# A change to a kernel

A Trainium2 kernel in raw Bass. Each change is traced through the code before it is run; then its result is given, and at the end why.

## The inputs

From the reference program:

~~~python
kernel_name = 'mk_xattn_ffn_d1_seqx_r4_076a68'
~~~

The reference program's inputs, by name, type and shape:

~~~text
x: float32 [4, 512, 1024]
ctx_4096: float32 [4, 64, 1024]
L0_xattn_Wq: float32 [1536, 1024]
L0_xattn_Wk: float32 [384, 1024]
L0_xattn_Wv: float32 [384, 1024]
L0_xattn_Wo: float32 [1024, 1536]
L0_ffn_gate_w: float32 [1024, 8]
L0_ffn_up_w: float32 [1024, 2048]
L0_ffn_down_w: float32 [2048, 1024]
L0_ffn_fc1_w: float32 [1024, 512]
L0_ffn_fc2_w: float32 [512, 1024]
L0_ffn_expert_w: float32 [512, 512]
L0_ffn_ln_gamma: float32 [1024]
L0_ffn_ln_beta: float32 [1024]
~~~

## The kernel

This version passes the check below. Parts that the changes do not touch are left out, as marked.

~~~python
import concourse.bass as bass
from concourse import mybir
from collections import namedtuple
from contextlib import ExitStack
def xattn_ffn_kernel(nc, x, xt, ctx, wqkv, wo, gate_w, up_w, down_w, fc1_w, fc2_w, expert_w, gamma, beta, out):
    f32 = mybir.dt.float32
    f32r = mybir.dt.float32r
    ALU = mybir.AluOpType
    ACT = mybir.ActivationFunctionType
    AX = mybir.AxisListType
    P = 128
    B, S, D = x.shape
    C = ctx.shape[2] // B
    T = S + C
    HD = 96
    E = wo.shape[0]
    H = E // HD
    KVE = (wqkv.shape[0] * P - E) // 2
# ... lines 19 to 25 left out
    DK = D // P
    ST = S // P
    NT = T // P + 1
    QC, KC = E // P, KVE // P
    FC, LC = F // P, L // P
    NB = S
    assert D == 1024 and S == 512 and C == 64 and NT == 5 and KC == 3 and QC == 12 and G == 4
    def dram(name, shape):
        return nc.dram_tensor(name, shape, f32, kind="Internal").ap()
    q_d = [dram(f"q_{h}_scratch", (B * E, S)) for h in ("hi", "lo")]
    k_d = [dram(f"k_{h}_scratch", (B * KVE, NT * P)) for h in ("hi", "lo")]
    v_d = [dram(f"v_{h}_scratch", (B * KV * T, HD)) for h in ("hi", "lo")]
    r_d = nc.dram_tensor("recip_scratch", (B * E // HD * S,), f32, kind="Internal").ap()
    o_d = dram("o_scratch", (B * E, S))
# ... lines 40 to 47 stand in the diff
    x_r = x.rearrange("b s d -> (b s) d")
    out_r = out.rearrange("b s d -> (b s) d")
    es = ExitStack()
    with es:
        SLOT = 2 * D
        PLAIN = [(i * D, D) for i in range(45)] + [(i * D, SLOT) for i in range(2, 40, 2)] + [(i * D, 4 * D) for i in (4, 8, 36, 40)]
        PLAIN += [(45 * D // 2, D), (45184, D), (46080, 96)]
        pieces = {}
        for first, n in PLAIN:
            with ExitStack() as at:
                if first:
                    at.enter_context(nc.sbuf_tensor(f"before_{first}_{n}", [P, first], f32))
                pieces[first, n] = at.enter_context(nc.sbuf_tensor(f"plain_{first}_{n}", [P, n], f32))
        MM = es.enter_context(nc.sbuf_tensor("operands", [P, 22 * SLOT + 1152], f32r))
        SF = es.enter_context(nc.sbuf_tensor("staging", [P, 10 * D], f32))
# ... lines 63 to 67 left out
        def plain(a, n):
            first, size = min((at for at in PLAIN if at[0] <= a and a + n <= sum(at)), key=lambda at: at[1])
            return pieces[first, size][:, a - first:a - first + n]
# ... lines 71 to 90 left out
        def sem(name, credit=0):
            s = es.enter_context(nc.semaphore(name))
            credits[name] = (s, credit)
            return s
# ... lines 95 to 97 left out
        def past(s, v):
            s, base = s if isinstance(s, Later) else (s, 0)
            return s, base + v + credits[s.name][1]
# ... lines 101 to 109 left out
        def norm_z(tag, xn, last_free, first=(6, 7), tiles=False):
# ... lines 111 to 126 left out
            def load(e, src, b):
                e.wait_ge(*past(zl if tiles else zt, b * DK))
                e.sem_inc(idle, 1)
                e.dma_start(xn, src[bass.ds(b * S, S), :].rearrange("(p t) d -> p t d" if tiles else "(t p) d -> p t d", p=P)).then_inc(ld, 16)
            def load_tile(e, src, t):
                e.dma_start(xn[:, t, :], src[t * P:(t + 1) * P, :]).then_inc(ld_t[t], 16)
# ... lines 133 to 177 left out
            def act_center(e, t):
                e.wait_ge(*past(cp, 1))
                e.activation(xn[:, t, :], xn[:, t, :], ACT.Identity, bias=nmean[:, t:t + 1]).then_inc(cx, 1)
            def act_scale(e, t):
                e.wait_ge(*past(ch, LN_CHAIN))
                e.wait_ge(*past(cx, (t + 1) // 2))
                e.activation(xn[:, t, :], xn[:, t, :], ACT.Copy, scale=rstd[:, t:t + 1]).then_inc(zn, 1)
            def act_sqrt(e, b, to=rt):
                e.wait_ge(*past(ch, b * LN_CHAIN + 14))
                e.activation(to, rec, ACT.Sqrt).then_inc(sq, 1)
# ... lines 188 to 271 left out
        def raw_low_done(e, n):
            if n < NF and n in BY_DVE:
                e.wait_ge(*past(w_lod, BY_DVE.index(n) + 1))
            else:
                e.wait_ge(*past(w_lop, BY_POOL.index(n) + 1 if n < NF else len(BY_POOL) + n - NF + 1))
        def raw_load(e, n):
# ... lines 278 to 281 left out
            src = ctx.rearrange("p k s -> p (k s)") if c == "ctx" else wqkv[c]
            e.dma_start(raw_half(n), src[:, h * NB:(h + 1) * NB]).then_inc(r_ld[ring(n)], 16)
# ... lines 284 to 414 left out
        def a_moments_out(e, b):
# ... lines 416 to 419 left out
            for q, src in enumerate((mean, rstd)):
                e.dma_start(m_d[q * S:(q + 1) * S].rearrange("(p t) -> p t", t=ST), src).then_inc(a_ms, 16)
# ... lines 422 to 535 left out
        def a_store(e, b, n):
            r = n % RS
            e.wait_ge(*past(a_ev, b * A_EV + n + 1))
            for i in range(2):
                if n < KC:
                    dst, src = k_d[i][bass.ds(b * KVE + n * P, P), 0:S], raw(stage[r][i])
                elif n < NQK:
                    dst, src = q_d[i][bass.ds(b * E + (n - KC) * P, P), :], raw(stage[r][i])
                else:
                    t = n - NQK
                    dst = v_rows[i][bass.ds(b * KV, KV), t * P:(t + 1) * P, :].rearrange("h s d -> s h d")
                    src = raw(stage[r][i][:, 0:KVE]).rearrange("p (h d) -> p h d", d=HD)
                e.dma_start(dst, src).then_inc(a_st[r], 16)
# ... lines 549 to 593 left out
        NH = NG * G
# ... lines 595 to 656 left out
        def b_load_vc(e, g, p):
            for i, to in ((0, vp[p][0][0:C]), (0, vp[p][0][C:P]), (1, vp[p][1][0:C])):
                e.dma_start(raw(to[:, ST, 0:HD]), v_d[i][bass.ds(g * T + S, C), :]).then_inc(b_vc[p], 16)
# ... lines 660 to 907 left out
        def b_act(e):
# ... lines 909 to 948 left out
            def wo_high(i, q, h):
                e.wait_ge(*past(wo_ld, (i * 2 + q) * 16 + 16))
                e.activation(wo_part(i, q, h * NB), wo_raw[:, h * NB:(h + 1) * NB], ACT.Copy).then_inc(wo_hi, 1)
# ... lines 952 to 1060 left out
        CU = QC // 4
# ... lines 1062 to 1069 left out
        cc_st = sem("c_stored")
        XB_MOVES = 2 * ST + 2
        bet_l, cc_xb, cc_xs = sem("c_beta_loaded"), sem("c_x1_beta"), sem("c_x1_beta_stored")
        def xb_tiles(n):
            at = 7 if n < XB_MOVES else 3
            return SF[:, at * D:(at + 1) * D], SF[:, (at + 1) * D:(at + 2) * D]
        def xb_add(e, n):
            e.wait_ge(*past(bet_l, 16 if n < XB_MOVES else 32))
            e.wait_ge(*past(cc_x1, n + 1))
            e.wait_ge(*past(cc_xs, 16 * n))
            beta_row, to = xb_tiles(n)
            e.tensor_tensor(to, XR, beta_row, ALU.add).then_inc(cc_xb, 1)
# ... lines 1082 to 1119 stand in the diff
                ins.then_inc(z_ch, 1)
                if last:
                    e.wait_ge(*past(z_ch, n[0]))
            e.wait_ge(*past(z_ld, 16 * j + 16))
            for t in range(nt):
                for h in range(2):
                    link(e.bn_stats(stats[:, t, h, :], xn[:, t, h * NB:(h + 1) * NB]), (t, h) == (nt - 1, 1))
            for t in range(nt):
                link(e.bn_aggr(mv[:, t, :], stats[:, t, :, :]), t == nt - 1)
            link(e.tensor_scalar(ve[:, 0:nt], mv[:, 0:nt, 1], EPS, None, ALU.add))
            link(e.reciprocal(rec[:, 0:nt], ve[:, 0:nt]))
            e.wait_ge(*past(z_sq, j + 1))
            link(e.tensor_tensor(nt1[:, 0:nt], rt[:, 0:nt], ve[:, 0:nt], ALU.mult))
            link(e.tensor_tensor(nt1[:, 0:nt], nt1[:, 0:nt], rt[:, 0:nt], ALU.mult))
            link(e.tensor_scalar(nt1[:, 0:nt], nt1[:, 0:nt], -0.5, 1.5, ALU.mult, ALU.add))
            link(e.tensor_tensor(rstd[:, 0:nt], nt1[:, 0:nt], rt[:, 0:nt], ALU.mult))
            assert n[0] == sum(Z_LINKS[:j + 1])
            for t in range(nt):
# ... lines 1138 to 1179 stand in the diff
        exT = [mmf(Z0 + i * LC * L, LC * L) for i in range(2)]
        f2 = [[mmf(Z0 + 2 * LC * L + (2 * r + i) * LC * FQ, LC * FQ) for i in range(2)] for r in range(2)]
        ex_raw = SF[:, 0:LC * L]
        f2_raw = [SF[:, 2 * D:3 * D], SF[:, 3 * D:4 * D]]
        f_out = SF[:, 4 * D:5 * D]
        f_xld, f_xhi, f_xlo = (sem(f"fold_expert_{n}") for n in ("loaded", "hi", "lo"))
        f_ld = [sem(f"fold_fc2_loaded{r}") for r in range(2)]
        f_hi, f_lo, f_mm = (sem(f"fold_{n}") for n in ("fc2_hi", "fc2_lo", "product"))
# ... lines 1188 to 1200 left out
        def f_product(e, i):
# ... lines 1202 to 1211 left out
            m.then_inc(f_mm, 1)
# ... lines 1213 to 1215 left out
        def f_fc2_hi(e, i):
            e.wait_ge(*past(f_ld[i % 2], 16 * (i // 2) + 16))
            if i > 1:
                e.wait_ge(*past(f_mm, i - 1))
            e.activation(f2[i % 2][0], f2_raw[i % 2], ACT.Copy).then_inc(f_hi, 1)
        def f_evac(e, i):
            e.wait_ge(*past(f_mm, i + 1))
# ... lines 1223 to 1230 left out
        def c_load_unit(e, b, t, u):
# ... lines 1232 to 1234 left out
            src = o_d[bass.ds(b * E + u * CU * P, CU * P), t * P:(t + 1) * P]
            e.dma_start(raw(cu[u][1]), src.rearrange("(c p) s -> p c s", p=P)).then_inc(cc_ld[u], 16)
# ... lines 1237 to 1246 left out
        def c_load_x(e, n):
            e.dma_start(XR, x_r[bass.ds(n * P, P), :]).then_inc(cc_xl, 16)
        LAST_C = B * ST - 1
        def c_sp_eng(e):
            def tiles(b, t0):
# ... lines 1252 to 1256 left out
                for t in range(t0, ST):
# ... lines 1258 to 1260 left out
                    e.wait_ge(*past(cc_x1, n))
                    e.sem_inc(idle, 1)
# ... lines 1263 to 1270 stand in the diff
                    if b == FB:
                        f_load(e, t)
                        if t:
                            f_store(e, t - 1)
                    if b == FB + 1 and t == 0:
                        f_store(e, NQ - 1)
# ... lines 1277 to 1283 left out
            e.dma_start(x1_d[(B * ST - 1) * P:B * ST * P, :], XR).then_inc(cc_st, 16)
# ... lines 1285 to 1293 left out
        def c_act(e):
            for n in range(B * ST):
# ... lines 1296 to 1331 stand in the diff
            u, c = k // CU, k % CU
            if c == 0:
                e.wait_ge(*past(cc_lo, n * 4 + u + 1))
            wh, wl = slot_hi(WO0 + k), slot_lo(WO0 + k)
            for h in range(2):
                hs = slice(h * NB, (h + 1) * NB)
                m = parts3(e, PS[:, c_bank0(n) + h, :], cu[u][0][:, c, :], cu[u][1][:, c, :],
                           wh[:, hs], wl[:, hs], k == 0, k == QC - 1)
# ... lines 1340 to 1350 left out
        def c_dve(e):
            def tile(n):
# ... lines 1353 to 1358 stand in the diff
                    if t == 0:
                        f_expert_lo(e)
                    f_fc2_lo(e, t)
# ... lines 1362 to 1390 stand in the diff
        NF5 = (FC + LC) // 4
        NIT = 2 * NF5
        NP = len(ORDER)
# ... lines 1394 to 1397 left out
        def weights_of(it):
            return sum(first <= it for first in FIRST_STEP) - 1
        def last_step(g):
            return FIRST_STEP[g + 1] - 1 if g + 1 < NW else NIT - 1
        Z_AT = {1: 4096, 5: 8192, 6: 36864, 2: 20480, 7: 12288, 3: 26624, 4: 32768}
# ... lines 1403 to 1408 left out
        zF = {p: plain(Z_AT[p] + SLOT, SLOT) for p in ORDER}
        wF = {p: plain(W_AT[p] + D, D) for p in ORDER}
        B12 = SF[:, D:3 * D]
        B22 = plain(Z_AT[5], SLOT)
# ... lines 1413 to 1422 left out
        za_ld = {p: later(a_ld_t[i], 16) for i, p in enumerate((1, 2, 3))}
        zb_ld = {n: later(b_row[i], 64 * NH // 2) for i, n in enumerate(("b12", "b22"))}
        zs_s, zh_s = sem("z_sums"), sem("z_operands_hi")
        zlo_v, zlo_g = sem("z_operands_lo_by_dve"), sem("z_operands_lo_by_pool")
        wa_ld = {1: later(a_st[0], 32 * B * a_uses(A_EV)[0]), 2: later(a_st[1], 32 * B * a_uses(A_EV)[1]), 4: later(a_ld_t[3], 16)}
        wb_ld = sem("w_a21_a22_staged")
        ws_s, wh_s = sem("w_sums"), sem("w_operands_hi")
        wlo_v, wlo_g = sem("w_operands_lo_by_dve"), sem("w_operands_lo_by_pool")
        d_mm = sem("d_products", NP)
# ... lines 1432 to 1435 left out
        d_gw, d_gm, d_gl, d_gt = (sem(f"d_gate_{n}") for n in ("weights", "product", "staged", "turned"))
        d_gc, d_rst, d_rld = sem("d_gate_chain"), sem("d_gate_stored"), sem("d_gate_spread")
        GW = mmf(45056, DK * 2 * NE).rearrange("p (k e) -> p k e", k=DK)
# ... lines 1439 to 1447 stand in the diff
        def scaled(it):
            return it in GATED
        def squares(it, part):
            order = ("11", "12") if scaled(it) else ("11", "22", "12", "21")
            return sum(2 if scaled(i) else 4 for i in range(it)) + order.index(part) + 1
        def h_ready(it, part):
            if scaled(it) and part in ("22", "21"):
                return past(d_wt, 2 * GATED.index(it) + (1 if part == "22" else 2))
            return past(d_sq, squares(it, part))
        def slot_bank(n):
            return 2 * ((n + 2) % 4)
        def slot_free(e, n):
            if n < 0:
                if n >= -2:
                    e.wait_ge(*past(cc_x1, B * ST + n + 1))
                else:
                    e.wait_ge(*past(f_ev, NQ))
                return
            it, p = n // NP, ORDER[n % NP]
            if p == 1:
                e.wait_ge(*past(d_s1, it + 1))
            else:
                e.wait_ge(*summed(it, {5: "u+p5", 6: "u", 2: "c11", 7: "c22", 3: "c12", 4: "c21"}[p]))
# ... lines 1471 to 1477 stand in the diff
            if g > 0:
                e.wait_ge(*after_product(last_step(g - 1), p))
            elif p in (7, 6, 2, 3, 4):
                unit = {7: 1, 6: 2, 2: 3, 3: 4, 4: 4}[p]
                e.wait_ge(*past(cc_use, LAST_C * 4 + unit))
        def wait_z_slot(e, q, p):
            if q > 0:
                e.wait_ge(*after_product(NF5 * q - 1, p))
# ... lines 1486 to 1541 stand in the diff
            e.wait_ge(*past(d_gw, 16))
            e.tensor_copy(GW[:, :, 0:NE], graw).then_inc(d_gw, 1)
            e.wait_ge(*past(d_gw, 17))
            e.tensor_tensor(GW[:, :, NE:2 * NE], graw, raw(GW[:, :, 0:NE]), ALU.subtract).then_inc(d_gw, 1)
# ... lines 1546 to 1552 stand in the diff
                e.tensor_tensor(zL[p][:, hs], zF[p][:, hs], raw(zH[p][:, hs]), ALU.subtract).then_inc(zlo_g, 1)
        def w_src(g, q):
            f, h = 2 * CHUNKS[FIRST_STEP[g]] + 2 * NF5 * (q // 2), q % 2
            w = up_w[f:f + 2] if f < FC else fc1_w[f - FC:f - FC + 2]
            return w[:, :, h * NB:(h + 1) * NB].rearrange("c p n -> p c n")
# ... lines 1558 to 1560 left out
        def w_stage(e, g):
            if g:
                e.wait_ge(*past(ws_s, 4 * g - 1))
            for to, q in ((A21, 2), (A22, 3)):
                e.dma_start(to.rearrange("p (c n) -> p c n", c=2), w_src(g, q)).then_inc(wb_ld, 16)
        def w_sum_op(e, g, p):
            to = wF[p]
# ... lines 1568 to 1571 left out
            elif p == 6:
                e.wait_ge(*past(wa_ld[1], 16 * g + 16))
                e.wait_ge(*past(ws_s, 4 * g + 1))
# ... lines 1575 to 1577 left out
            else:
                e.wait_ge(*past(wa_ld[2], 16 * g + 16))
                e.wait_ge(*past(ws_s, 4 * g + 2))
                m = e.tensor_tensor(to, wF[2], wF[6], ALU.subtract)
            m.then_inc(ws_s, 1)
        def w_hi_op(e, g, p):
            if p in (1, 2, 4):
                e.wait_ge(*past(wa_ld[p], 16 * g + 16))
            else:
                e.wait_ge(*past(ws_s, 4 * g + W_SUMS.index(p) + 1))
            e.activation(wH[p], wF[p], ACT.Copy).then_inc(wh_s, 1)
        def w_lo_op(e, g, p):
            e.wait_ge(*past(wh_s, NP * g + W_HI.index(p) + 1))
# ... lines 1591 to 1598 stand in the diff
                w_load_op(e, 0, 1)
# ... lines 1600 to 1611 stand in the diff
            w_load_op(e, 0, 2)
            z_load_op(e, 0, 3)
            w_load_op(e, 0, 4)
        def h_store(e, it, i):
            m, q, f = STORED_AS[i], it // NF5, 2 * CHUNKS[it]
            e.dma_start(hm_d[m - 1][q * P:(q + 1) * P, f * S:(f + 2) * S], OUT[i]).then_inc(d_os[i].sem, 16)
        def d_sp_eng(e):
            def gates_spread(b):
# ... lines 1620 to 1622 left out
                if b >= 2:
                    e.wait_ge(*h_ready(max(it for it in GATED if it < NF5), "21"))
# ... lines 1625 to 1630 left out
            for it in range(NIT):
                q, dc, g = it // NF5, it % NF5, weights_of(it)
                prepare = it + 1 in FIRST_STEP
                if it and it in FIRST_STEP:
                    w_load_op(e, g, 4)
# ... lines 1636 to 1650 stand in the diff
                    w_load_op(e, g + 1, 1)
                if it == NF5 - 1:
# ... lines 1653 to 1658 left out
                if it == NF5 - 1:
# ... lines 1660 to 1685 stand in the diff
                    z_load_op(e, 1, 2)
                if it == NIT - 1:
                    e_first_loads(e)
                e.wait_ge(*h_ready(it, "11"))
# ... lines 1690 to 1695 stand in the diff
                    z_load_op(e, 1, 3)
# ... lines 1697 to 1701 left out
        def d_pe(e):
# ... lines 1703 to 1722 left out
            for it in range(NIT):
                q, dc = it // NF5, it % NF5
                for s, p in enumerate(ORDER):
                    if dc == 0:
                        z_done(e, q, p)
                    if it in FIRST_STEP:
# ... lines 1729 to 1746 stand in the diff
                n = squares(it, part)
                e.wait_ge(*summed(it, "c" + part))
# ... lines 1749 to 1760 stand in the diff
                q, g = it // NF5, weights_of(it)
# ... lines 1762 to 1764 left out
                if it == NF5:
                    z_hi(e, 1, 3)
                e.wait_ge(*after_product(it, 1))
                if it == 0:
                    e.wait_ge(*past(cc_xb, B * ST))
# ... lines 1770 to 1780 left out
                if it == NF5 - 1:
                    z_hi(e, 1, 1)
# ... lines 1783 to 1787 left out
                    w_hi_op(e, g + 1, 6)
# ... lines 1789 to 1796 stand in the diff
                if it == NF5 - 1:
                    z_hi(e, 1, 6)
# ... lines 1799 to 1805 left out
                if it == NF5 - 1:
                    z_hi(e, 1, 5)
                    z_hi(e, 1, 7)
                    z_hi(e, 1, 2)
                if end:
# ... lines 1811 to 1816 stand in the diff
        def d_dve(e):
            def gate_out(b):
                e.wait_ge(*past(d_gm, b + 1))
                e.wait_ge(*past(d_gt, b))
                for t in range(ST):
                    m = e.tensor_copy(gT[t], PS[0:2 * NE, gate_bank(NF5 * (b // 2) + b % 2), t * P:(t + 1) * P])
                m.then_inc(d_gl, 1)
            def gate_chain(b):
                n = [0]
                def link(ins):
                    n[0] += 1
# ... lines 1828 to 1834 stand in the diff
                    link(e.max(gtop[:, t, :], g8[:, t, :]))
                link(e.tensor_tensor(rw[:, b * ST:(b + 1) * ST], gtop[:, :, 0], gtop[:, :, 1], ALU.add))
                assert n[0] == GC
            def weighted(it, h, r):
                e.wait_ge(*past(d_rld, 16 * (2 * (it // NF5) + 2)))
                for c in range(2):
                    half = h[:, c * NB:(c + 1) * NB].rearrange("m (t p) -> m t p", t=ST)
                    m = e.tensor_tensor(half, half, RW_T[r], ALU.mult)
                m.then_inc(d_wt, 1)
            def u_sums(it):
# ... lines 1845 to 1848 left out
                if it == 0:
                    e.wait_ge(*past(cc_xs, 16 * B * ST))
                    e.wait_ge(*past(cc_st, 16 * B * ST))
# ... lines 1852 to 1878 left out
            def add(it, n, to, a, b, op):
# ... lines 1880 to 1883 left out
                e.tensor_tensor(to, a, b, op).then_inc(d_hs, 1)
# ... lines 1885 to 1896 left out
            for it in range(NIT):
                q, dc, g = it // NF5, it % NF5, weights_of(it)
# ... lines 1899 to 1901 left out
                if dc in (1, 2):
                    gate_out(2 * q + dc - 1)
# ... lines 1904 to 1925 stand in the diff
                if end:
                    for j in range(NPAIR):
                        e_weights_lo(e, 0, j)
# ... lines 1929 to 1942 stand in the diff
                    w_sum_op(e, g + 1, 7)
                    w_lo_op(e, g + 1, 1)
                if it == NF5 - 1:
# ... lines 1946 to 1951 stand in the diff
                    w_lo_op(e, g + 1, 6)
                    w_lo_op(e, g + 1, 2)
                    w_lo_op(e, g + 1, 7)
            h21(NIT - 1)
# ... lines 1956 to 1965 stand in the diff
                if it and it in FIRST_STEP:
# ... lines 1967 to 1973 stand in the diff
        PASSES = [2, 4, 1, 3, 6, 5, 7]
# ... lines 1975 to 1978 left out
        EU = NPAIR
# ... lines 1980 to 2029 left out
        def e_weights_add(e, s, j):
            if PASSES[s] in SECOND_OF:
                m = staged_before(s) * NPAIR + j
                to = w_plain(s, j)
                e.wait_ge(*past(ew_ld[j], 16 * s + 16))
                e.wait_ge(*past(ew_sg[m % 3], 16 * (m // 3) + 16))
                e.tensor_tensor(to, to, stg[m % 3], ALU.subtract if PASSES[s] in (4, 3) else ALU.add).then_inc(ew_ad, 1)
# ... lines 2037 to 2044 left out
        def e_unit_load(e, n):
# ... lines 2046 to 2050 left out
            if u == 0 and pr % ST == 0:
                e.wait_ge(*past(d_os[i], 16 * NF5 * (pr // ST + 1)))
            q, t = pr // ST, pr % ST
            src = hm_d[PASSES[s] - 1][q * P:(q + 1) * P, u * EU * S:(u + 1) * EU * S].rearrange("p (c t n) -> p t c n", c=EU, t=ST)[:, t]
            e.dma_start(raw(eu[n % NU][1]).rearrange("p (c n) -> p c n", c=EU), src).then_inc(e_ld[n % NU].sem, 16)
# ... lines 2056 to 2094 left out
        def e_sp_eng(e):
            for g in range(NPR * NPASS):
                s, pr = g // NPR, g % NPR
                if s + 1 < NPASS:
                    for j in PREP.get(pr, ()):
                        if s == 0 and j == 0:
                            e.wait_ge(*past(zs_s, 8))
                            e.wait_ge(*past(ws_s, 4 * NW))
# ... lines 2103 to 2108 left out
                if s == 2 and pr == 4:
                    e.wait_ge(*past(cc_xs, 16 * B * ST))
# ... lines 2111 to 2139 left out
        def e_act(e):
            def sums(g):
# ... lines 2142 to 2145 left out
                if PASSES[s] == 2:
                    if g == 0:
                        e.wait_ge(*past(ws_s, 4 * NW))
# ... lines 2149 to 2180 left out
        def e_dve(e):
            def norm(i):
                y, _ = ln_tile(i)
# ... lines 2184 to 2262 left out
        def _(e):
# ... lines 2264 to 2273 left out
        def _(e):
# ... lines 2275 to 2288 left out
        def _(e):
# ... lines 2290 to 2296 left out
        def _(e):
# ... lines 2298 to 2304 left out
        def _(e):
# ... lines 2306 to 2347 left out
~~~

## The check

Each version is built for the chip and then run in the instruction-level simulator with its race detector on. The run must end, and the outputs must be finite and agree with the reference within bounds. A version can fail by a data race, a semaphore race, a deadlock, NaN or inf, wrong values, a read of memory that it has not written, or a refusal by the build. The simulator fills memory that was never written with NaN and refuses most reads of bytes that still belong to an earlier tile.

## Change 1, to the kernel above

~~~diff
--- before.py
+++ after.py
@@ -40,8 +40,7 @@
     x1_d = dram("x1_scratch", (B * S, D))
     hm_d = [dram(f"h_operand{m}_scratch", (B // 2 * P, (F + L) // 2 // P * S)) for m in range(1, 8)]
     w_d = dram("fold_scratch", (L, D))
-    z_d = dram("z_scratch", (B * S, D))
-    zt_d = dram("z_turned_scratch", (B * P, D // P * S))
+    zt_d = dram("z_turned_scratch", (B * 32, 32 * S))
     xb_d = dram("x1_beta_scratch", (B * S, D))
     rw_d = nc.dram_tensor("route_scratch", (B * S,), f32, kind="Internal").ap()
     m_d = nc.dram_tensor("moments_scratch", (2 * S,), f32, kind="Internal").ap()
@@ -1082,38 +1081,26 @@
         def xb_store(e, n):
             e.wait_ge(*past(cc_xb, n + 1))
             e.dma_start(xb_d[n * P:(n + 1) * P, :], xb_tiles(n)[1]).then_inc(cc_xs, 16)
-        Z_JOBS = [(0, (0, 1, 2, 3)), (1, (0, 1, 2, 3)), (2, (0, 1, 2, 3)), (3, (0, 1)), (3, (2, 3))]
-        Z_LINKS = [3 * len(ts) + 6 for _, ts in Z_JOBS]
-        ZT0, ZT_RING = 36864, 45184
-        z_ld, z_ch, z_sq, z_dn = sem("z_x1_loaded"), sem("z_chain"), sem("z_sqrt"), sem("z_normalized")
-        z_st, z_tn = sem("z_stored"), sem("z_turned")
-        z_bk = [sem(f"z_blocks_loaded{h}") for h in range(2)]
-        z_tw = sem("z_turned_stored")
-        z_tr = [sem(f"z_turned_part_stored{r}", 16) for r in range(2)]
-        TURNED_WHOLE = 2 * DK
-        turned_whole = plain(ZT0, DK * S)
+        Z_JOBS = [(2 * i, 2 * i + 1) for i in range(6)] + [(12 + i,) for i in range(4)]
+        Z_EARLY = 6
+        Z_LINKS = [3 * len(ts) + 6 for ts in Z_JOBS]
+        Z_TURNS = [2 * len(ts) for ts in Z_JOBS]
+        z_ld, z_ch, z_sq, z_dn, z_tn = (sem(f"z_{n}") for n in ("x1_loaded", "chain", "sqrt", "normalized", "turned"))
+        z_tr = [sem(f"z_turned_stored{r}") for r in range(3)]
         def z_rows(j):
-            b, ts = Z_JOBS[j]
-            to = (plain(2 * SLOT, 2 * SLOT), plain(4 * SLOT, 2 * SLOT), SF[:, 6 * D:10 * D])[j] if j < 3 else SF[:, D:3 * D]
+            to = (plain(8 * D, SLOT), plain(10 * D, SLOT))[j % 2] if j < Z_EARLY else SF[:, D:2 * D]
             return to.rearrange("p (t d) -> p t d", d=D)
-        def z_blocks(hb):
-            b, h = hb // 2, hb % 2
-            to = plain((2 + 2 * b) * SLOT + h * SLOT, SLOT) if b < 2 else SF[:, D:3 * D]
-            return to.rearrange("p (k s) -> p k s", s=S)
-        def z_turned(n):
-            if n < TURNED_WHOLE:
-                return turned_whole[:, n % DK * S:(n % DK + 1) * S]
-            return plain(ZT_RING + n % 2 * S, S)
+        def z_turned(j):
+            to = (plain((4 if j < 4 else 36) * D, SLOT), plain((6 if j < 4 else 38) * D, SLOT))[j % 2] if j < Z_EARLY else SF[:, 2 * D:3 * D]
+            return to.rearrange("p (t d) -> p t d", d=D)
         def z_load(e, j):
-            b, ts = Z_JOBS[j]
-            e.wait_ge(*past(cc_st, 16 * (b * ST + ts[-1] + 1)))
-            if j == 2:
-                e.wait_ge(*past(cc_xb, XB_MOVES))
-                e.wait_ge(*past(cc_xs, 16 * XB_MOVES))
-            src = x1_d[(b * ST + ts[0]) * P:(b * ST + ts[-1] + 1) * P, :]
-            e.dma_start(z_rows(j), src.rearrange("(t p) d -> p t d", p=P)).then_inc(z_ld, 16)
+            ts = Z_JOBS[j]
+            e.wait_ge(*past(cc_st, 16 * (ts[-1] + 1)))
+            if j >= 2:
+                e.wait_ge(*past(z_tn, sum(Z_TURNS[:j - 1] if j < Z_EARLY else Z_TURNS[:j])))
+            e.dma_start(z_rows(j), x1_d[ts[0] * P:(ts[-1] + 1) * P, :].rearrange("(t p) d -> p t d", p=P)).then_inc(z_ld, 16)
         def z_norm(e, j):
-            xn, nt = z_rows(j), len(Z_JOBS[j][1])
+            xn, nt = z_rows(j), len(Z_JOBS[j])
             n = [sum(Z_LINKS[:j])]
             def link(ins, last=True):
                 n[0] += 1
@@ -1138,42 +1125,29 @@
                 m = e.tensor_scalar(xn[:, t, :], xn[:, t, :], mv[:, t, 0:1], rstd[:, t:t + 1], ALU.subtract, ALU.mult)
             m.then_inc(z_dn, 1)
         def z_root(e, j):
-            nt = len(Z_JOBS[j][1])
+            nt = len(Z_JOBS[j])
             e.wait_ge(*past(z_ch, sum(Z_LINKS[:j]) + 3 * nt + 2))
             e.activation(rt[:, 0:nt], rec[:, 0:nt], ACT.Sqrt).then_inc(z_sq, 1)
+        def z_turn(e, j):
+            e.wait_ge(*past(z_dn, j + 1))
+            z_stored(e, j - 2 if j < Z_EARLY else j - 1)
+            for t in range(len(Z_JOBS[j])):
+                for h in range(2):
+                    hs = slice(h * NB, (h + 1) * NB)
+                    e.transpose(z_turned(j)[:, t, hs], z_rows(j)[:, t, hs]).then_inc(z_tn, 1)
+        def z_stored(e, j):
+            if j >= Z_EARLY:
+                e.wait_ge(*past(z_tr[2], 64 * (j - Z_EARLY + 1)))
+            elif j >= 0:
+                e.wait_ge(*past(z_tr[j % 2], 128 * (j // 2 + 1)))
         def z_out(e, j):
-            b, ts = Z_JOBS[j]
-            e.wait_ge(*past(z_dn, j + 1))
-            to = z_d[(b * ST + ts[0]) * P:(b * ST + ts[-1] + 1) * P, :]
-            e.dma_start(to.rearrange("(t p) d -> p t d", p=P), z_rows(j)).then_inc(z_st, 16)
-        def z_blocks_in(e, hb):
-            b, h = hb // 2, hb % 2
-            e.wait_ge(*past(z_st, 16 * (b + 1 if b < 3 else len(Z_JOBS))))
-            if b >= 2:
-                e.wait_ge(*past(z_tn, 4 * hb))
-            rows = z_d[b * S:(b + 1) * S, :].rearrange("(u i) (k g j) -> k g i u j", i=32, g=4, j=32)
-            for i in range(4):
-                for g in range(4):
-                    e.dma_start(z_blocks(hb)[32 * g:32 * g + 32, i, :].rearrange("p (u j) -> p u j", j=32),
-                                rows[4 * h + i, g]).then_inc(z_bk[h], 16)
-        def z_turn(e, hb, i):
-            n = 4 * hb + i
-            if i == 0:
-                e.wait_ge(*past(z_bk[hb % 2], 256 * (hb // 2 + 1)))
-            if n == 0:
-                e.wait_ge(*past(f_mm, NQ))
-            if n == DK:
-                e.wait_ge(*past(z_tw, 16))
-            if n >= TURNED_WHOLE:
-                e.wait_ge(*past(z_tr[n % 2], 16 * ((n - TURNED_WHOLE) // 2)))
-            e.transpose(z_turned(n), z_blocks(hb)[:, i, :]).then_inc(z_tn, 1)
-        def z_turned_out(e, b):
-            e.wait_ge(*past(z_tn, DK * (b + 1)))
-            e.dma_start(zt_d[b * P:(b + 1) * P, :], turned_whole).then_inc(z_tw, 16)
-        def z_part_out(e, n):
-            b, k = n // DK, n % DK
-            e.wait_ge(*past(z_tn, n + 1))
-            e.dma_start(zt_d[b * P:(b + 1) * P, k * S:(k + 1) * S], z_turned(n)).then_inc(z_tr[n % 2], 16)
+            e.wait_ge(*past(z_tn, sum(Z_TURNS[:j + 1])))
+            for t, n in enumerate(Z_JOBS[j]):
+                b, s0 = n // ST, n % ST * P
+                to = zt_d[32 * b:32 * b + 32, :].rearrange("j (u s) -> j u s", s=S)
+                for a in range(4):
+                    e.dma_start(to[:, :, s0 + 32 * a:s0 + 32 * a + 32],
+                                z_turned(j)[32 * a:32 * a + 32, t, :].rearrange("j (u i) -> j u i", i=32)).then_inc(z_tr[2 if j >= Z_EARLY else j % 2], 16)
         NQ = 4
         FQ = D // NQ
         FB = 1
@@ -1263,8 +1237,9 @@
                     e.dma_start(x1_d[bass.ds(n * P - P, P), :], XR).then_inc(cc_st, 16)
                     e.wait_ge(*past(cc_st, n * 16))
                     e.sem_inc(idle, 1)
+                    e.wait_ge(*past(cc_xb, n))
+                    c_load_x(e, n)
                     xb_store(e, n - 1)
-                    c_load_x(e, n)
                     if n == XB_MOVES:
                         e.wait_ge(*past(f_st, 16 * NQ))
                         e.dma_start(xb_tiles(n)[0], beta.partition_broadcast(P)).then_inc(bet_l, 16)
@@ -1296,36 +1271,28 @@
                 b, t = n // ST, n % ST
                 if n == FB * ST:
                     f_expert_hi(e)
-                if n in (6, 10, 14):
-                    z_root(e, (n - 6) // 4)
+                if n >= 5 and n % 2 == 1:
+                    z_root(e, (n - 5) // 2)
                 if n:
                     c_units_hi(e, n, (0, 1))
-                if n in (5, 9, 13):
-                    z_load(e, (n - 5) // 4)
-                if n in (7, 11):
-                    z_blocks_in(e, 2 * ((n - 7) // 4))
+                if n >= 4 and n % 2 == 0:
+                    z_load(e, (n - 4) // 2)
                 if n:
                     c_units_hi(e, n, (2, 3))
-                if n in (7, 11):
-                    z_blocks_in(e, 2 * ((n - 7) // 4) + 1)
                 if b == FB:
                     f_fc2_hi(e, t)
                     if t:
                         f_evac(e, t - 1)
                 if n == (FB + 1) * ST:
                     f_evac(e, NQ - 1)
-                if n in (6, 10, 14):
-                    z_out(e, (n - 6) // 4)
-                if n in (8, 12):
-                    z_turned_out(e, (n - 8) // 4)
+                if n >= 5 and n % 2 == 1:
+                    z_out(e, (n - 5) // 2)
             z_hi(e, 0, 1)
             w_hi_op(e, 0, 1)
             w_hi_op(e, 0, 5)
         def c_pool(e):
             for n in range(1, B * ST):
                 c_units_lo(e, n, range(4) if n > 1 else (2, 3))
-                xb_add(e, n - 1)
-            xb_add(e, LAST_C)
         def c_bank0(n):
             return 2 * (n % 2)
         def c_step(e, n, t, k):
@@ -1353,6 +1320,7 @@
                 e.wait_ge(*past(cc_use, n * 4 + 4))
                 e.wait_ge(*past(cc_xl, n * 16 + 16))
                 e.tensor_tensor(XR, PS[:, c_bank0(n):c_bank0(n) + 2, :].rearrange("p b n -> p (b n)"), XR, ALU.add).then_inc(cc_x1, 1)
+                xb_add(e, n)
             for n in range(B * ST - 1):
                 b, t = n // ST, n % ST
                 if b == FB:
@@ -1362,29 +1330,26 @@
                 tile(n)
                 if n == 2:
                     gate_weights(e)
-                if n in (4, 8, 12):
-                    z_norm(e, (n - 4) // 4)
-                if n in (7, 11):
-                    for i in range(DK):
-                        z_turn(e, 2 * ((n - 7) // 4) + i // 4, i % 4)
+                if n >= 3 and n % 2 == 1:
+                    z_norm(e, (n - 3) // 2)
+                    z_turn(e, (n - 3) // 2)
                 if n == LAST_C - 2:
                     w_sum_op(e, 0, 5)
                     z_sum(e, 0, 5)
             z_sum(e, 0, 6)
+            z_lo(e, 0, 1)
+            z_sum(e, 0, 7)
             w_sum_op(e, 0, 6)
             w_lo_op(e, 0, 5)
-            z_lo(e, 0, 1)
-            z_sum(e, 0, 7)
             w_sum_op(e, 0, 7)
             w_lo_op(e, 0, 1)
             z_lo(e, 0, 5)
             tile(LAST_C)
             z_sum(e, 0, 4)
             w_sum_op(e, 0, 3)
-            z_lo(e, 0, 6)
-            w_lo_op(e, 0, 6)
-            z_lo(e, 0, 7)
-            z_lo(e, 0, 3)
+            for p in (6, 2):
+                z_lo(e, 0, p)
+                w_lo_op(e, 0, p)
         ORDER = [1, 5, 6, 2, 7, 3, 4]
         DS = 4
         HK = DK // 2
@@ -1439,9 +1404,10 @@
         gTs = sm[:, 216:216 + P]
         gT = [gTs[32 * t:32 * t + 2 * NE, :] for t in range(ST)]
         GC = 7
-        Z_SUMS, Z_HI, Z_LO_V, Z_LO_G = [5, 6, 7, 4], [1, 6, 5, 7, 2, 3, 4], [1, 5, 6, 7, 3], [2, 4]
+        Z_SUMS, Z_HI = [5, 6, 7, 4], ([1, 5, 6, 2, 7, 3, 4], [1, 6, 5, 7, 2, 3, 4])
+        Z_LO = ([1, 5, 6, 2, 7, 3], [1, 5, 6, 2, 7, 3])
         W_SUMS, W_HI = [5, 6, 7, 3], [1, 5, 6, 2, 7, 3, 4]
-        W_LO_V, W_LO_G = ([5, 1, 6], [5, 1, 6, 2, 7]), ([7, 2, 3, 4], [3, 4])
+        W_LO_V, W_LO_G = ([5, 1, 6, 2, 7, 3], [5, 1, 6, 2, 7]), ([4], [3, 4])
         SUM = {"u": 1, "u+p5": 2, "c11": 3, "u+p7": 4, "c22": 5, "c12": 6, "c21": 7}
         def summed(it, what):
             return past(d_sm, 7 * it + SUM[what])
@@ -1471,7 +1437,7 @@
         def product_bank(it, p):
             return pair(slot_bank(NP * it + ORDER.index(p)))
         def gate_bank(it):
-            return slot_bank(NP * (it + 1) + 1)
+            return slot_bank(NP * (it + 1) + 2)
         def after_product(it, p):
             return past(d_mm, NP * it + ORDER.index(p) + 1)
         def wait_slot(e, g, p):
@@ -1486,56 +1452,63 @@
             elif p in (7, 2, 3, 4):
                 e.wait_ge(*past(cc_use, LAST_C * 4 + {7: 1, 2: 2, 3: 3, 4: 4}[p]))
         def z_done(e, q, p):
-            if p in Z_LO_V:
-                e.wait_ge(*past(zlo_v, q * len(Z_LO_V) + Z_LO_V.index(p) + 1))
+            if p in Z_LO[q]:
+                e.wait_ge(*past(zlo_v, q * len(Z_LO[0]) + Z_LO[q].index(p) + 1))
             else:
-                e.wait_ge(*past(zlo_g, 2 * (q * len(Z_LO_G) + Z_LO_G.index(p) + 1)))
+                e.wait_ge(*past(zlo_g, 2 * q + 2))
         def w_done(e, g, p):
             if p in W_LO_V[g > 0]:
                 e.wait_ge(*past(wlo_v, (len(W_LO_V[0]) + (g - 1) * len(W_LO_V[1]) if g else 0) + W_LO_V[g > 0].index(p) + 1))
             else:
                 e.wait_ge(*past(wlo_g, (len(W_LO_G[0]) + (g - 1) * len(W_LO_G[1]) if g else 0) + W_LO_G[g > 0].index(p) + 1))
-        def zt_half(b, h):
-            return zt_d[b * P:(b + 1) * P, h * SLOT:(h + 1) * SLOT]
+        def zt_load(e, to, b, h, signal):
+            src = zt_d[32 * b:32 * b + 32, :].rearrange("j (k g s) -> j g k s", g=4, s=S)
+            for g in range(4):
+                e.dma_start(to[32 * g:32 * g + 32, :].rearrange("j (k s) -> j k s", s=S), src[:, g, h * HK:(h + 1) * HK, :]).then_inc(signal, 16)
         def z_load_op(e, q, p):
             wait_z_slot(e, q, p)
             b, h = {1: (2 * q, 0), 2: (2 * q, 1), 3: (2 * q + 1, 1)}[p]
-            e.dma_start(zF[p], zt_half(b, h)).then_inc(za_ld[p].sem, 16)
+            zt_load(e, zF[p], b, h, za_ld[p].sem)
         def z_stage(e, q, which):
             if which == "b12":
-                e.dma_start(B12, zt_half(2 * q + 1, 0)).then_inc(zb_ld["b12"].sem, 16)
+                zt_load(e, B12, 2 * q + 1, 0, zb_ld["b12"].sem)
             else:
                 wait_z_slot(e, q, 5)
-                e.dma_start(B22, zt_half(2 * q + 1, 1)).then_inc(zb_ld["b22"].sem, 16)
+                zt_load(e, B22, 2 * q + 1, 1, zb_ld["b22"].sem)
         def z_sum(e, q, p):
             to = zF[p]
             wait_z_slot(e, q, p)
+            if q == 0 and p in (5, 6):
+                e.wait_ge(*past(z_tn, sum(Z_TURNS[:Z_EARLY])))
+            if q == 0 and p == 6:
+                z_stored(e, Z_EARLY - 2)
+                z_stored(e, Z_EARLY - 1)
             if p == 5:
-                e.wait_ge(*past(zb_ld["b12"], 16 * q + 16))
-                e.wait_ge(*past(za_ld[1], 16 * q + 16))
+                e.wait_ge(*past(zb_ld["b12"], 64 * q + 64))
+                e.wait_ge(*past(za_ld[1], 64 * q + 64))
                 m = e.tensor_tensor(to, B12, zF[1], ALU.subtract)
             elif p == 6:
-                e.wait_ge(*past(zb_ld["b22"], 16 * q + 16))
+                e.wait_ge(*past(zb_ld["b22"], 64 * q + 64))
                 e.wait_ge(*past(zs_s, 4 * q + 1))
                 m = e.tensor_tensor(to, B22, zF[5], ALU.subtract)
             elif p == 7:
                 m = e.tensor_tensor(to, B22, B12, ALU.subtract)
             else:
-                e.wait_ge(*past(za_ld[2], 16 * q + 16))
+                e.wait_ge(*past(za_ld[2], 64 * q + 64))
                 e.wait_ge(*past(zs_s, 4 * q + 2))
                 m = e.tensor_tensor(to, zF[2], zF[6], ALU.subtract)
             m.then_inc(zs_s, 1)
         def z_hi(e, q, p):
             if p in (1, 2, 3):
-                e.wait_ge(*past(za_ld[p], 16 * q + 16))
+                e.wait_ge(*past(za_ld[p], 64 * q + 64))
             elif p == 5:
                 e.wait_ge(*past(zs_s, 4 * q + 3))
             else:
                 e.wait_ge(*past(zs_s, 4 * q + Z_SUMS.index(p) + 1))
             e.activation(zH[p], zF[p], ACT.Copy).then_inc(zh_s, 1)
         def z_lo(e, q, p):
-            e.wait_ge(*past(zh_s, NP * q + Z_HI.index(p) + 1))
-            if p == 6:
+            e.wait_ge(*past(zh_s, NP * q + Z_HI[q].index(p) + 1))
+            if p in (6, 2):
                 e.wait_ge(*past(zs_s, 4 * q + 4))
             e.tensor_tensor(zL[p], zF[p], raw(zH[p]), ALU.subtract).then_inc(zlo_v, 1)
         def gate_weights(e):
@@ -1546,7 +1519,7 @@
             e.wait_ge(*past(d_gw, 18))
             e.memset(gTs, 0.0).then_inc(d_gw, 1)
         def z_lo_pool(e, q, p):
-            e.wait_ge(*past(zh_s, NP * q + Z_HI.index(p) + 1))
+            e.wait_ge(*past(zh_s, NP * q + Z_HI[q].index(p) + 1))
             e.wait_ge(*past(zs_s, 4 * q + 4))
             for h in range(2):
                 hs = slice(h * D, (h + 1) * D)
@@ -1591,8 +1564,6 @@
             e.tensor_tensor(wL[p], wF[p], raw(wH[p]), ALU.subtract).then_inc(wlo_v, 1)
         def w_lo_pool(e, g, p):
             e.wait_ge(*past(wh_s, NP * g + W_HI.index(p) + 1))
-            if p == 2:
-                e.wait_ge(*past(ws_s, 4 * g + 4))
             e.tensor_tensor(wL[p], wF[p], raw(wH[p]), ALU.subtract).then_inc(wlo_g, 1)
         def d_first_loads(e, n):
             if n == LAST_C - 4:
@@ -1600,12 +1571,13 @@
             if n == LAST_C - 3:
                 e.wait_ge(*past(f_lo, NQ))
                 w_stage(e, 0)
-                e.wait_ge(*past(z_tw, 16))
+                z_stored(e, 2)
+                z_stored(e, 3)
                 z_load_op(e, 0, 1)
             if n == LAST_C - 2:
-                e.wait_ge(*past(z_tw, 32))
                 z_stage(e, 0, "b12")
             if n == LAST_C - 1:
+                e.wait_ge(*past(z_tn, sum(Z_TURNS[:Z_EARLY])))
                 z_stage(e, 0, "b22")
         def d_next_loads(e):
             z_load_op(e, 0, 2)
@@ -1636,15 +1608,13 @@
                 if prepare:
                     w_stage(e, g + 1)
                 if it == NF5 - 1:
-                    e.wait_ge(*past(z_tr[0], 128))
-                    e.wait_ge(*past(z_tr[1], 128))
+                    z_stored(e, Z_EARLY - 2)
+                    z_stored(e, Z_EARLY - 1)
+                    z_stored(e, len(Z_JOBS) - 1)
                     z_stage(e, 1, "b12")
                 if it == 0:
                     e.wait_ge(*past(zs_s, 3))
-                    z_blocks_in(e, 4)
-                if it == 3:
-                    z_part_out(e, 24)
-                    z_part_out(e, 25)
+                    z_load(e, Z_EARLY)
                 if it:
                     h_out_late(it - 1)
                 if prepare:
@@ -1660,26 +1630,6 @@
                     z_stage(e, 1, "b22")
                 if dc in (1, 2):
                     gates_spread(2 * q + dc - 1)
-                if it == 0:
-                    for n in range(16, 20):
-                        z_part_out(e, n)
-                    z_blocks_in(e, 5)
-                    for n in range(20, 24):
-                        z_part_out(e, n)
-                    z_load(e, 3)
-                if it == 1:
-                    z_out(e, 3)
-                    e.wait_ge(*past(z_st, 64))
-                    z_load(e, 4)
-                if it == 2:
-                    z_out(e, 4)
-                    z_blocks_in(e, 6)
-                if it == 3:
-                    z_part_out(e, 26)
-                    z_part_out(e, 27)
-                    z_blocks_in(e, 7)
-                    for n in range(28, 32):
-                        z_part_out(e, n)
                 if prepare:
                     w_load_op(e, g + 1, 2)
                 if it == NF5 - 1:
@@ -1690,6 +1640,10 @@
                 h_store(e, it, 0)
                 e.wait_ge(*h_ready(it, "22"))
                 h_store(e, it, 1)
+                if it < 4:
+                    z_out(e, Z_EARLY + it)
+                if it < 3:
+                    z_load(e, Z_EARLY + it + 1)
                 e.wait_ge(*past(d_hs, 5 * it + 1))
                 h_store(e, it, 4)
                 if it == NF5 - 1:
@@ -1729,18 +1683,18 @@
                         w_done(e, weights_of(it), p)
                     n, b = NP * it + s, 2 * q + dc - 1
                     slot_free(e, n - 4)
-                    if dc in (1, 2) and p == 5:
+                    if dc in (1, 2) and p == 6:
                         e.wait_ge(*past(d_gl, b + 1))
-                    if dc in (1, 2) and p == 6:
+                    if dc in (1, 2) and p == 2:
                         e.wait_ge(*past(d_gc, GC * b + 1))
                     product(it, s, 0)
                     product(it, s, 1)
-                    if dc in (1, 2) and p == 1:
+                    if dc in (1, 2) and p == 5:
                         e.wait_ge(*past(d_gl, b + 1))
                         slot_free(e, n - 2)
                         e.transpose(PS[:, slot_bank(n + 2) + 1, 0:P], gTs, ident[:]).then_inc(d_gt, 1)
                 if dc in (0, 1):
-                    slot_free(e, NP * (it + 1) - 3)
+                    slot_free(e, NP * (it + 1) - 2)
                     gate(2 * q + dc, it)
         def d_act(e):
             def square(it, part, h):
@@ -1749,12 +1703,12 @@
                 e.activation(h, h, ACT.Relu).then_inc(d_rl, 1)
                 e.wait_ge(*past(d_rl, n))
                 e.activation(h, h, ACT.Square).then_inc(d_sq, 1)
+            z_hi(e, 0, 5)
             z_hi(e, 0, 6)
-            z_hi(e, 0, 5)
-            z_hi(e, 0, 7)
             w_hi_op(e, 0, 6)
             z_hi(e, 0, 2)
             w_hi_op(e, 0, 2)
+            z_hi(e, 0, 7)
             w_hi_op(e, 0, 7)
             z_hi(e, 0, 3)
             for it in range(NIT):
@@ -1789,8 +1743,6 @@
                 if end:
                     for j in range(3, NPAIR):
                         e_weights_hi(e, 0, j)
-                if it in (1, 2):
-                    z_root(e, it + 2)
                 square(it, "11", O11)
                 if prepare:
                     w_hi_op(e, g + 1, 2)
@@ -1811,6 +1763,8 @@
                     for n in range(3, NU):
                         e_unit_hi(e, n)
                 square(it, "12", O12)
+                if it < 4:
+                    z_root(e, Z_EARLY + it)
                 if prepare:
                     w_hi_op(e, g + 1, 3)
             assert scaled(NIT - 1)
@@ -1828,7 +1782,7 @@
                     ins.then_inc(d_gc, 1)
                     e.wait_ge(*past(d_gc, GC * b + n[0]))
                 e.wait_ge(*past(d_gt, b + 1))
-                turned = slot_bank(NP * (NF5 * (b // 2) + b % 2 + 1) + 2) + 1
+                turned = slot_bank(NP * (NF5 * (b // 2) + b % 2 + 1) + 3) + 1
                 link(e.tensor_copy(gsum, PS[:, turned, 0:P].rearrange("p (t e) -> p t e", t=ST)[:, :, 0:2 * NE]))
                 link(e.tensor_tensor(g8, gsum[:, :, 0:NE], gsum[:, :, NE:2 * NE], ALU.add))
                 for t in range(ST):
@@ -1904,22 +1858,27 @@
                 if it == NF5:
                     z_sum(e, 1, 4)
                     z_lo(e, 1, 6)
+                    z_lo(e, 1, 2)
                 if it:
                     add_2_3(it - 1)
                     add_4_5(it - 1)
                 if dc in (1, 2):
                     gate_chain(2 * q + dc - 1)
                 if it == 0:
-                    for i in range(4):
-                        z_turn(e, 4, i)
-                if it == 3:
-                    for i in range(4):
-                        z_turn(e, 6, i)
+                    z_lo(e, 0, 7)
+                    w_lo_op(e, 0, 7)
+                if it == NF5:
+                    z_lo(e, 1, 7)
                 if prepare:
                     w_sum_op(e, g + 1, 5)
                 if it == NF5 - 1:
                     z_sum(e, 1, 5)
                 u_sums(it)
+                if it == 0:
+                    z_lo(e, 0, 3)
+                    w_lo_op(e, 0, 3)
+                if it == NF5:
+                    z_lo(e, 1, 3)
                 if prepare:
                     w_sum_op(e, g + 1, 6)
                     w_lo_op(e, g + 1, 5)
@@ -1929,14 +1888,6 @@
                 if it == NF5 - 1:
                     z_sum(e, 1, 6)
                     z_lo(e, 1, 1)
-                if it == NF5:
-                    z_lo(e, 1, 7)
-                    z_lo(e, 1, 3)
-                if it in (1, 2):
-                    z_norm(e, it + 2)
-                if it in (0, 3):
-                    for i in range(4):
-                        z_turn(e, 5 if it == 0 else 7, i)
                 h11(it)
                 h22(it)
                 if prepare:
@@ -1946,6 +1897,9 @@
                     z_sum(e, 1, 7)
                     z_lo(e, 1, 5)
                 h12(it)
+                if it < 4:
+                    z_norm(e, Z_EARLY + it)
+                    z_turn(e, Z_EARLY + it)
                 add_1(it)
                 if prepare:
                     w_sum_op(e, g + 1, 3)
@@ -1956,10 +1910,6 @@
             add_2_3(NIT - 1)
             add_4_5(NIT - 1)
         def d_pool(e):
-            w_lo_pool(e, 0, 7)
-            z_lo_pool(e, 0, 2)
-            w_lo_pool(e, 0, 2)
-            w_lo_pool(e, 0, 3)
             w_lo_pool(e, 0, 4)
             z_lo_pool(e, 0, 4)
             for it in range(NIT):
@@ -1967,7 +1917,6 @@
                     w_lo_pool(e, weights_of(it), 3)
                     w_lo_pool(e, weights_of(it), 4)
                 if it == NF5:
-                    z_lo_pool(e, 1, 2)
                     z_lo_pool(e, 1, 4)
             for n in range(NU):
                 e_unit_lo(e, n)
~~~

### Trace

1. Hunks in order.
- DRAM: `z_d` goes; `zt_d` becomes (B*32, 32*S).
- Z jobs: six pairs and four singles, new `z_rows`/`z_turned`, `z_tr[0..2]`, per-block `z_out`.
- SP: `wait_ge(cc_xb, n)` and `c_load_x` before `xb_store`; late z jobs at it 0..3.
- ACT: a new timetable. Pool: `xb_add` goes to DVE `tile`.
- Orders `Z_LO`, `Z_HI`, `W_LO_*`; `gate_bank` slot +2, turned slot +3.
- `zt_load`: four DMAs, so counts of 64. DVE takes z_lo of 2 and, at g = 0, w_lo of 2, 7, 3 from Pool.

2. Layout arithmetic. Input token 32a+i, feature 32u+j lies at partition 32a+i, column 32u+j. The blockwise DVE transpose (32x32 blocks, as the Trainium skill's Vector page states) puts it at partition 32a+j, column 32u+i. `z_out` writes row 32b+j, column u*S + s0+32a+i. `zt_load` splits columns as `(k g s)`, so u=4k+g, and places the value at partition 32g+j, chunk k. Feature 32u+j = 128k+32g+j, which is the wanted layout. Source `src[:, g, 0:4, :]` is (32,4,512) and `to` holds 32 x 2048. The values are right.

3. Counts. `z_out` of a pair is 2 tiles x 4 DMAs x 16 = 128; a single gives 64. `z_stored(2)` waits 256 on `z_tr[0]`, `z_stored(5)` 384 on `z_tr[1]`, `z_stored(9)` 256 on `z_tr[2]`. Can a later job fill an earlier count? `z_turn(j)` waits `z_stored(j-2)` (or j-1 late) before job j can be stored, so each wait sees only its own jobs. `zt_load` adds 64, matched by 64q+64.

4. Early buffers. Rows: 8192..10240 and 10240..12288. Turned: 4096..6144, 6144..8192 for j<4, then 36864..38912 and 38912..40960. All are PLAIN pieces. `z_load(2)` waits z_tn for job 0 (4), `z_load(5)` for jobs 0..3 (16): each row buffer is turned before reload.

5. The removed block held `if n == 0: wait f_mm NQ`, guarding 36864 against the fold operands. Does job 4's turn now race with them? It runs on DVE after tile(11). `xb_add(10)` on the same DVE waited `bet_l` 32, which SP issues after `wait_ge(f_st, 16*NQ)`, which follows the fold evacuations and so the products. That chain closes it. Jobs 0..3 run during the fold, at 4096..12288. Sizes fit a fold of 8192 columns ending at GW's 45056, but Z0 itself is left out. 8192..12288 is now written from ACT n=4 instead of n=9; `wait_z_slot(0,5)` names no C-phase user, and 4096..8192 was already used at n=5.

6. XR and beta. DVE tile(n): x1, then `xb_add(n)`, waiting cc_xs 16n. SP iteration n: wait cc_x1 n, store, wait cc_xb n, `c_load_x(n)`, `xb_store(n-1)`. For n=1: tile(1) needs x1's load, issued after cc_xb 1, given by xb_add(0), whose cc_xs wait is 0. xb_add(1) needs store 0, issued right after that load. At n=10 the beta load needs f_st; `f_store(NQ-1)` stands at n=8. No cycle; XR is not reloaded before both readers finish.

7. DVE/ACT cycle? Job j: norm after tile(2j+3), load on ACT n=2j+4, root at n=2j+5 start. j=0: ACT n=4 ends with `f_fc2_hi(0)`, no DVE need visible. j=1: before ACT n=7, `f_evac(1)` needs f_lo(1), done by DVE before tile(5). j=2: before ACT n=9, `f_evac(3)` needs f_fc2_lo(3), before tile(7). j=5: DVE after tile(13) waits ACT n=15's root, past `c_units_hi(14)`; PE tile 13 and bank space from tile(12) are available. SP at n=14 waits z_tn 24 before `b22`; this would cycle only if unit 14 loads came after it. The placement of `c_load_unit` is left out. No printed line makes the cycle.

8. Handover. SP n=12 waits z_stored(2),(3) before zF[1] (6144..8192), so zH[1] is covered through za_ld; tiles 0..7 are then in DRAM for `b12`. `b22` and `z_sum(0,5)` wait z_tn 24, clearing 8192..12288. `z_sum(0,6)` also waits z_stored(4),(5) before 38912; `z_hi(0,6)` follows zs_s 2, clearing 36864. z_out(5) is at ACT n=15, needing units of tile 15, whose PSUM was freed by tile(13). No loop.

9. Late jobs. `z_load(6)` waits zs_s 3, so B12 readers are done with SF[D:3D]. It=0: DVE h12(0), z_norm(6) waits root; ACT roots after square "12", fed by h12. SP waits z_tn 26 in `z_out(6)`, then loads job 7 and only then stores h4. DVE's needs up to there are issued earlier by SP. Job 9 is stored at it=3; NF5-1 waits z_stored(9) before `b12`. The old code's it=3 outputs after that wait already needed NF5>4.

10. Orders. DVE z_lo q0: 1,5,6,2,7,3, equal to `Z_LO[0]`; q1: 1,5 then 6,2,7,3. w_lo g0: 5,1,6,2,7,3. ACT z_hi q0: 1,5,6,2,7,3 as `Z_HI[0]`; q1 stays 1,6,5,7,2. Pool: z 4 gives 2q+2; w g0 is [4]. The ws_s wait for w 2 is removed; DVE does `w_sum_op(0,3)` before `w_lo_op(0,2)`, as it does for g>0, which is program order and not a wait. PE product 7 of it 0 waits z_lo(0,7), before `u_sums(0)`; product 3 waits z_lo(0,3), after u_sums, which by `SUM` names no p3 result.

11. Gate banks. Gate takes slot NP(it+1)+2 after slot_free(NP(it+1)-2), its predecessor by 4. Transpose at p=5: n=NP*it+1, slot n+2 = +3, slot_free(n-2) good; `turned` reads +3, product p=2 waits d_gc, p=6 waits d_gl. The transpose needs c21(it-1). The tail shows h21 before add_2_3, and add_2_3(it-1) precedes gate_chain, so DVE has supplied it.

12. Is the 64-count safe for reused semaphores? `later(a_ld_t[i],16)` bases count only earlier uses. Further reuse after D stands in unseen lines. Semaphore number falls from 11 to 8.

13. Weighing: no printed fault. The riskiest new access is job 4's turn into 36864 without the f_mm wait, closed by `xb_add`'s bet_l wait. Residual risk is SP/ACT blocking at n=14 and the earlier use of 8192..12288. The forecast is a pass.

Verdict before the run: it passes the check (chance of passing: 80 in 100).

### Result

The version passed the check. It also gave the right result on a Trainium2 chip.

## Why change 1 passed

A near version failed with a data race:

~~~text
RaceCondition: Single-core race (core 0)
READ(operands) without proper synchronization with prior op WRITE(plain_36864_2048) which is DVE instruction #937, but this READ is only synchronized with DVE instructions through #936.
Prior Instruction I-7866 : DVE StreamTranspose wait:S[z_normalized]>=1 out=[dt.float32@plain_36864_2048_set:[[2048, 128], [1, 512]]] in=[dt.float32@plain_8192_2048_set:[[2048, 128], [1, 512]]]  update:S[z_turned]++1
[cut]
~~~

From that version to this one:

~~~diff
--- before.py
+++ after.py
@@ -1092,5 +1092,5 @@
             return to.rearrange("p (t d) -> p t d", d=D)
         def z_turned(j):
-            to = (plain(36 * D, SLOT), plain(38 * D, SLOT))[j % 2] if j < Z_EARLY else SF[:, 2 * D:3 * D]
+            to = (plain((4 if j < 4 else 36) * D, SLOT), plain((6 if j < 4 else 38) * D, SLOT))[j % 2] if j < Z_EARLY else SF[:, 2 * D:3 * D]
             return to.rearrange("p (t d) -> p t d", d=D)
         def z_load(e, j):
@@ -1572,10 +1572,8 @@
                 e.wait_ge(*past(f_lo, NQ))
                 w_stage(e, 0)
-                z_stored(e, 0)
-                z_stored(e, 1)
+                z_stored(e, 2)
+                z_stored(e, 3)
                 z_load_op(e, 0, 1)
             if n == LAST_C - 2:
-                z_stored(e, 2)
-                z_stored(e, 3)
                 z_stage(e, 0, "b12")
             if n == LAST_C - 1:
~~~

The place where this version could most easily have broken is the target of the early turns. The change removes `e.wait_ge(*past(f_mm, NQ))` from `z_turn`. Printed sizes give the fold operands 8192 columns from `Z0`; if they end at `GW`'s 45056, they start at 36864.

Job 0 is turned on the Vector queue after `tile(3)`. ACT issues `f_expert_hi` at n=4 ahead of `z_load(e, 0)`, so a turn into 36864 could land on fold operands still to be read.

The near version did this with `plain(36 * D, SLOT)` for jobs 0, 2 and 4, and `plain(38 * D, SLOT)` for jobs 1, 3 and 5. Its message names I-7866, a transpose waiting for `z_normalized` 1 and writing `plain_36864_2048`, against an unordered READ of `operands`. The message does not name the reader; it is likely a fold read.

The passing line is `(4 if j < 4 else 36) * D`: jobs 0 to 3 go to 4096 and 6144. Job 4 is turned after `tile(11)`, whose queue already passed `xb_add(10)` and its `bet_l` 32 wait. SP issues that beta load only after `e.wait_ge(*past(f_st, 16 * NQ))`.

Because zH[1] and zF[1] occupy 4096..6144 and 6144..8192, `z_stored(e, 2)` and `z_stored(e, 3)` now precede `z_load_op(e, 0, 1)`. What failure omitting them would give was not run. The ordering rule comes from the race message and the code.

The trace in hindsight. The forecast was right. Step 5 decided it, by the `bet_l` and `f_st` chain for job 4; step 8 closed the reuse of 6144..8192. One claim in step 5 is false: "Jobs 0..3 run during the fold". Job 3 is turned after `tile(9)`, when ACT has already passed `f_evac(e, NQ - 1)` at n=8, and job 0 is issued before `f_expert_lo`. The conclusion stands, since these jobs avoid 36864. Step 5 left `Z0` and earlier users of 8192..12288 open, step 7 the place of `c_load_unit`, and step 12 the later reuse of semaphores. All rested on left-out lines; the passing run shows no race or deadlock there in the simulator.

To carry over. When a wait that guarded a buffer is removed and its writer moves earlier, compute each job's address range against operands still live, and find for every job left in the old range another chain to the last reader. For jobs moved to a new range, check that its next writer waits for their stores.
